# A change to a kernel

A Trainium2 kernel in raw Bass. Each change is traced through the code before it is run; then its result is given, and at the end why.

## The inputs

From the reference program:

~~~python
kernel_name = 'mk_adaln_ffn_d2_seqx_r4_a31d63'
~~~

The reference program's inputs, by name, type and shape:

~~~text
x: float32 [32, 64, 1024]
itok_B_0_15: int32 [32]
L0_cond_weights: float32 [16, 64, 64]
L0_ffn_w12: float32 [2048, 1024]
L0_ffn_b12: float32 [2048]
L0_ffn_w3: float32 [1024, 1024]
L0_ffn_b3: float32 [1024]
L1_cond_W: float32 [1024, 1024]
L1_cond_lora_A: float32 [16, 1024, 16]
L1_cond_lora_B: float32 [16, 16, 1024]
L1_ffn_W_org: float32 [1024, 1024]
L1_ffn_lora_down: float32 [8, 1024, 64]
L1_ffn_lora_up: float32 [8, 64, 1024]
L1_ffn_lora_keys: float32 [8, 128]
L1_ffn_Wq: float32 [128, 1024]
~~~

## The kernel

This version passes the check below. Parts that the changes do not touch are left out, as marked.

~~~python
from contextlib import ExitStack
import concourse.bass as bass
from concourse import mybir
from concourse.alu_op_type import AluOpType as ALU
F32 = mybir.dt.float32
F32R = mybir.dt.float32r
I32 = mybir.dt.int32
ACT = mybir.ActivationFunctionType
AX_X = mybir.AxisListType.X
P = 128
B, S, D = 32, 64, 1024
K = D // P
HALVES = 2
TOK = B * S // HALVES
TN = 512
TILES = TOK // TN
BT = TN // S
BH = TOK // S
PAIRS = BH // 2
RANK = 16
E, ER = 8, 64
KE = E * ER // P
NCOND = 16
COND = 0
UPGATE = COND + PAIRS
DOWN = UPGATE + 2 * K
LORA_A = DOWN + K
LINEAR = LORA_A + TILES
EXPERT_IN = LINEAR + K
FINAL = EXPERT_IN + KE
UNITS = FINAL + K + K // 2
USES = UNITS // 2
LOADS = USES - 1
BANK_USES = [22, 22, 21, 21, 2, 2]
FULLS = [22, 4, 21, 0, 1]
USE_UPGATE, USE_DOWN, USE_LINEAR, USE_EXPERT = 0, 8, 12, 16
USE_FINAL = [18, 18, 17, 17]
EXPERT_BANK = [0, 2, 4, 0]
EXPERT_USE = [16, 16, 1, 17]
EXPERT_FILL = [17, 17, 1, 18]
FINAL_FILL = [19, 1, 18]
KEY = 128
SCORE_SCALE = 1.0 / (S * KEY ** 0.5)
USE_XR = 0
def build(nc, x_pairs, x_t, idx, cond_w, w_upgate, b_upgate, w_down, b_down,
          w_linear, lora_a, lora_b, w_org, exp_in, exp_out, keys_t, wq_t, out_t):
    with ExitStack() as ctx:
        def sb(name, shape, dt=F32):
            return ctx.enter_context(nc.sbuf_tensor(name, shape, dt))
        def sem(name):
            return ctx.enter_context(nc.semaphore(name))
        even_hi, even_lo = sb("even_hi", [P, K, TOK], F32R), sb("even_lo", [P, K, TOK], F32R)
        odd_hi, odd_lo = sb("odd_hi", [P, K, TOK], F32R), sb("odd_lo", [P, K, TOK], F32R)
        inner = sb("inner", [P, 2, KE, TOK], F32R)
        g_hi, g_lo = inner[:, 0], inner[:, 1]
        xr = inner[:, :, 0]
        bs = inner[:, :, 1, 0:2 * TILES * P].rearrange("p h (s t m) -> p h s t m", s=2, t=TILES)
        w_hi, w_lo = sb("w_hi", [P, 2, K, P], F32R), sb("w_lo", [P, 2, K, P], F32R)
        w_raw = sb("w_raw", [P, 2, K * P])
        gathered = sb("gathered", [P, TILES, D])
        mix_hi, mix_lo = sb("mix_hi", [P, PAIRS, P], F32R), sb("mix_lo", [P, PAIRS, P], F32R)
        work = sb("work", [P, 4, TN])
        idx_sb = sb("idx_sb", [1, B], I32)
        b_up_sb = sb("b_up_sb", [P, 2 * K])
        b_dn_sb = sb("b_dn_sb", [P, K])
        keys_sb = sb("keys_sb", [P, E])
        mask = sb("mask", [P, BT])
        ident = sb("ident", [BH, BH])
        y_sum = sb("y_sum", [P, K, BH])
        q_sb = sb("q_sb", [P, BH])
        smax, sbias = sb("smax", [BH, 1]), sb("sbias", [BH, 1])
        ssum, sinv = sb("ssum", [BH, 1]), sb("sinv", [BH, 1])
        sexp = sb("sexp", [BH, E])
        coef_rows = sb("coef_rows", [BH, E, ER])
        coef = sb("coef", [P, KE, BH])
        banks = ctx.enter_context(nc.psum_tensor("banks", [P, 8, TN], F32))
        mixed = [banks[:, 4:6, :].rearrange("p a (c m) -> p (a c) m", m=P),
                 banks[:, 6:8, :].rearrange("p a (c m) -> p (a c) m", m=P)]
        router = banks[:, 7, :]
        small_loaded = sem("small_loaded")
        idx_loaded = sem("idx_loaded")
        mix_zeroed = sem("mix_zeroed")
        consts_made = sem("consts_made")
        raw_loaded = [sem(f"raw_loaded{s}") for s in range(2)]
        a_gathered = [sem(f"a_gathered{s}") for s in range(2)]
        w_hi_done = [sem(f"w_hi_done{s}") for s in range(2)]
        w_ready = [sem(f"w_ready{s}") for s in range(2)]
        unit_done = [sem(f"unit_done{s}") for s in range(2)]
        cond_gathered = sem("cond_gathered")
        mix_hi_done = sem("mix_hi_done")
        mix_ready = sem("mix_ready")
        b_gathered = sem("b_gathered")
        b_hi_done = sem("b_hi_done")
        b_split = sem("b_split")
        wq_loaded = sem("wq_loaded")
        mixed_hi_done = sem("mixed_hi_done")
        mixed_free = [sem(f"mixed_free{j}") for j in range(2)]
        bank_full = [sem(f"bank_full{b}") for b in range(5)]
        bank_free = [sem(f"bank_free{b}") for b in range(6)]
        gated_hi_done = [sem(f"gated_hi_done{t}") for t in range(TILES)]
        gated_ready = [sem(f"gated_ready{t}") for t in range(TILES)]
        xres_loaded = [sem(f"xres_loaded{t}") for t in range(TILES)]
        x1_hi_done = [sem(f"x1_hi_done{t}") for t in range(TILES)]
# ... lines 104 to 109 left out
        q_full = sem("q_full")
# ... lines 111 to 121 left out
        stored = [sem(f"stored{b}") for b in range(4)]
        passed = sem("passed")
        FIRST = 1
        def start_from_one(eng, semaphores):
            for semaphore in semaphores:
                eng.sem_inc(semaphore, FIRST)
        def wait_alone(eng, semaphore, count):
            eng.wait_ge(semaphore, count)
            eng.sem_inc(passed, 1)
        def use(h, u):
            return h * USES + u
        def load_count(h, pair, gather_seen):
            return h * LOADS + pair + 1 - gather_seen
        def tok(t):
            return slice(t * TN, (t + 1) * TN)
        def wait_group(eng, h, b, s, fills, pair):
            if b % 2 == 0:
                eng.wait_ge(bank_full[b], h * FULLS[b] + fills)
            else:
                eng.wait_ge(unit_done[s], FIRST + use(h, pair) + 1)
        def in_order(unit):
            return unit.rearrange("p k m -> p (k m)")
        def as_gathered(raw):
            return raw.rearrange("p (b k r) -> p b k r", k=K, r=RANK)
        def of_gather(unit):
            return unit.rearrange("p k (b r) -> p b k r", r=RANK)
        def chunk(buf, k, t):
            return buf[:, bass.ds(k, 1), tok(t)].rearrange("p a n -> p (a n)")
        def sync_engine(sp):
            sp.dma_start(idx_sb[:, :], idx).then_inc(idx_loaded, 16)
            sp.wait_ge(idx_loaded, 16)
            def load(h, pair, s, src, seen):
                sp.wait_ge(w_ready[s], FIRST + use(h, pair))
                sp.dma_start(w_raw[:, s, :], src).then_inc(raw_loaded[s], 16)
            def half(h):
                wait_alone(sp, q_full, FIRST + h)
                with sp.Fori(0, PAIRS) as pair:
                    for j in range(2):
                        v = sp.value_load(idx_sb[0:1, bass.ds(h * BH + pair * 2 + j, 1)],
                                          min_val=0, max_val=NCOND - 1)
                        sp.dma_start(gathered[j * S:(j + 1) * S, 0, bass.ds(pair * S, S)],
                                     cond_w[v]).then_inc(cond_gathered, 16)
                with sp.Fori(0, PAIRS // 2) as i:
                    for s in range(2):
                        load(h, COND // 2 + i, s, x_pairs[h * PAIRS + i * 2 + s], 0)
                wait_alone(sp, mix_ready, 2 * h + 2)
                wait_alone(sp, b_split, FIRST + h * K)
                for b in range(BH):
                    v = sp.value_load(idx_sb[0:1, bass.ds(h * BH + b, 1)], min_val=0, max_val=NCOND - 1)
                    r = (b % BT) * RANK
                    sp.dma_start(gathered[r:r + RANK, b // BT, :], lora_b[v]).then_inc(b_gathered, 16)
                with sp.Fori(0, K) as m:
                    for s in range(2):
                        load(h, UPGATE // 2 + m, s, w_upgate[m * 2 + s], 0)
                with sp.Fori(0, K // 2) as i:
                    for s in range(2):
                        load(h, DOWN // 2 + i, s, w_down[i * 2 + s], 0)
                for t in range(TILES):
                    wait_alone(sp, w_ready[t], FIRST + use(h, LORA_A // 2))
                    with sp.Fori(0, BT) as b:
                        v = sp.value_load(idx_sb[0:1, bass.ds(h * BH + t * BT + b, 1)],
                                          min_val=0, max_val=NCOND - 1)
                        sp.dma_start(w_raw[:, t, bass.ds(b * P, P)], lora_a[v]).then_inc(a_gathered[t], 16)
                with sp.Fori(0, K // 2) as i:
                    for s in range(2):
                        load(h, LINEAR // 2 + i, s, w_linear[i * 2 + s], 1)
                for s in range(2):
                    load(h, EXPERT_IN // 2, s, exp_in[s], 1)
                sp.wait_ge(b_split, FIRST + (h + 1) * K)
                sp.dma_start(gathered[:, 0, :], wq_t).then_inc(wq_loaded, 16)
                for s in range(2):
                    load(h, EXPERT_IN // 2 + 1, s, exp_in[2 + s], 1)
                with sp.Fori(0, 2) as q:
                    srcs = [w_org[q * 4], w_org[q * 4 + 1], exp_out[q * 2],
                            w_org[q * 4 + 2], w_org[q * 4 + 3], exp_out[q * 2 + 1]]
                    for j, src in enumerate(srcs):
                        load(h, FINAL // 2 + q * 3 + j // 2, j % 2, src, 1)
            with sp.Fori(0, HALVES) as h:
                half(h)
            load(HALVES, 0, 0, x_pairs[0], 0)
        def pool_engine(pool):
            start_from_one(pool, stored)
            for dst, src in ((b_up_sb, b_upgate), (b_dn_sb, b_down), (keys_sb, keys_t)):
                pool.dma_start(dst[:, :], src).then_inc(small_loaded, 16)
            pool.memset(mask[:, :], 1.0).then_inc(consts_made, 1)
            pool.memset(ident[:, :], 0.0).then_inc(consts_made, 1)
            pool.wait_ge(consts_made, 2)
            pool.affine_select(out=mask[:, :], in_=mask[:, :], compare_op=ALU.is_ge, fill=0.0, base=0,
                               pattern=[[-RANK, BT]], channel_multiplier=1).then_inc(consts_made, 1)
            pool.wait_ge(consts_made, 3)
            pool.affine_select(out=mask[:, :], in_=mask[:, :], compare_op=ALU.is_ge, fill=0.0, base=RANK - 1,
                               pattern=[[RANK, BT]], channel_multiplier=-1).then_inc(consts_made, 1)
            pool.affine_select(out=ident[:, :], in_=ident[:, :], compare_op=ALU.not_equal, fill=1.0, base=0,
                               pattern=[[-1, BH]], channel_multiplier=1).then_inc(consts_made, 1)
            def load_xres(h, n, t):
                pool.dma_start(work[:, t, :], x_t[n, :, bass.ds(h * TOK + t * TN, TN)]).then_inc(
                    xres_loaded[t], 16)
            def half(h):
                for t in range(TILES):
                    pool.wait_ge(bank_free[2 + t], FIRST + h * BANK_USES[2] + USE_DOWN)
                    load_xres(h, 0, t)
                with pool.Fori(0, K // 2 - 1) as i:
                    for j in range(2):
                        for t in range(TILES):
                            b = 2 * j + t
                            pool.wait_ge(bank_free[b], FIRST + h * BANK_USES[b] + USE_DOWN + i + 1)
                            load_xres(h, i * 2 + j + 1, t)
                for t in range(TILES):
                    pool.wait_ge(bank_free[t], FIRST + h * BANK_USES[t] + USE_DOWN + K // 2)
                    load_xres(h, K - 1, t)
                with pool.Fori(0, K // 2) as i:
                    for b in range(4):
                        pool.wait_ge(out_ready[b], h * (K // 2) + i + 1)
                        pool.dma_start(out_t[i * 2 + b // 2, :, bass.ds(h * TOK + (b % 2) * TN, TN)],
                                       work[:, b, :]).then_inc(out_stored[b], 16)
                    for b in range(4):
                        pool.wait_ge(out_stored[b], (h * (K // 2) + i + 1) * 16)
                        pool.sem_inc(stored[b], 1)
            with pool.Fori(0, HALVES) as h:
                half(h)
        def tensor_engine(pe):
            start_from_one(pe, unit_done + [q_full])
            def product(out, stat_hi, stat_lo, mov_hi, mov_lo, start, stop):
                pe.matmul(out, stat_hi, mov_hi, start=start, stop=False)
                pe.matmul(out, stat_hi, mov_lo, start=False, stop=False)
                return pe.matmul(out, stat_lo, mov_hi, start=False, stop=stop)
            def chunks(b, s, hi, lo, t, count=K, tile0=0, start=True, stop=True, last_wait=None):
                for k in range(count):
                    if k == count - 1 and last_wait is not None:
                        last_wait()
                    last = product(banks[:, b, :], w_hi[:, s, tile0 + k, :], w_lo[:, s, tile0 + k, :],
                                   hi[:, k, tok(t)], lo[:, k, tok(t)],
                                   start and k == 0, stop and k == count - 1)
                return last
            def half(h):
                wait_alone(pe, mix_ready, 2 * h + 2)
                with pe.Fori(0, PAIRS // 2) as i:
                    for j in range(2):
                        pe.wait_ge(w_ready[j], FIRST + use(h, COND // 2 + i) + 1)
                        pe.wait_ge(mixed_free[j], FIRST + h * (PAIRS // 2) + i)
                        mh = mix_hi[:, bass.ds(i * 2 + j, 1), :].rearrange("p a m -> p (a m)")
                        ml = mix_lo[:, bass.ds(i * 2 + j, 1), :].rearrange("p a m -> p (a m)")
                        for c in range(K):
                            last = product(mixed[j][:, c, :], w_hi[:, j, c, :], w_lo[:, j, c, :], mh, ml,
                                           True, True)
                        last.then_inc(unit_done[j], 1)
                for j in range(2):
                    wait_alone(pe, mixed_free[j], FIRST + (h + 1) * (PAIRS // 2))
                with pe.Fori(0, K) as m:
                    for s in range(2):
                        pe.wait_ge(w_ready[s], FIRST + use(h, UPGATE // 2 + m) + 1)
                        for t in range(TILES):
                            b = 2 * s + t
                            pe.wait_ge(bank_free[b], FIRST + h * BANK_USES[b] + USE_UPGATE + m)
                            chunks(b, s, even_hi, even_lo, t).then_inc(unit_done[s] if t else bank_full[b], 1)
                with pe.Fori(0, K // 2) as i:
                    for s in range(2):
                        pe.wait_ge(w_ready[s], FIRST + use(h, DOWN // 2 + i) + 1)
                        for t in range(TILES):
                            b = 2 * s + t
                            pe.wait_ge(bank_free[b], FIRST + h * BANK_USES[b] + USE_DOWN + i)
                            pe.wait_ge(gated_ready[t], h * K + K - 1)
                            chunks(b, s, odd_hi, odd_lo, t,
                                   last_wait=lambda: pe.wait_ge(gated_ready[t], h * K + K),
                                   ).then_inc(unit_done[s] if t else bank_full[b], 1)
                for t in range(TILES):
                    pe.wait_ge(w_ready[t], FIRST + use(h, LORA_A // 2) + 1)
                    pe.wait_ge(x1_ready[t], h * K + K - 1)
                    chunks(4 + t, t, even_hi, even_lo, t,
                           last_wait=lambda: pe.wait_ge(x1_ready[t], h * K + K),
                           ).then_inc(unit_done[t], 1)
                with pe.Fori(0, K // 2) as i:
                    for s in range(2):
                        pe.wait_ge(w_ready[s], FIRST + use(h, LINEAR // 2 + i) + 1)
                        for t in range(TILES):
                            b = 2 * s + t
                            pe.wait_ge(bank_free[b], FIRST + h * BANK_USES[b] + USE_LINEAR + i)
                            chunks(b, s, even_hi, even_lo, t, stop=False)
                            pe.wait_ge(xr_ready[t], h + 1)
                            product(banks[:, b, :], bs[:, 0, s, t], bs[:, 1, s, t], xr[:, 0, tok(t)],
                                    xr[:, 1, tok(t)], False, True).then_inc(unit_done[s] if t else bank_full[b], 1)
                for e in range(KE):
                    s = e % 2
                    pe.wait_ge(w_ready[s], FIRST + use(h, EXPERT_IN // 2 + e // 2) + 1)
                    for t in range(TILES):
                        b = EXPERT_BANK[e] + t
                        if e in (0, 1, 3):
                            pe.wait_ge(bank_free[b], FIRST + h * BANK_USES[b] + EXPERT_USE[e])
                        pe.wait_ge(bank_free[t], FIRST + h * BANK_USES[t] + USE_EXPERT)
                        chunks(b, s, odd_hi, odd_lo, t,
                               last_wait=lambda: pe.wait_ge(bank_free[2 + t], FIRST + h * BANK_USES[2] + USE_EXPERT),
                               ).then_inc(unit_done[s] if t else bank_full[b], 1)
                        if e == 1 and t == 0:
                            pe.wait_ge(q_copied, h + 1)
                            pe.wait_ge(small_loaded, 48)
                            pe.matmul(router[0:BH, 32:32 + E], q_sb[:, :], keys_sb[:, :],
                                      start=True, stop=True).then_inc(scores_full, 1)
                    if e == 0:
                        pe.wait_ge(wq_loaded, (h + 1) * 16)
                        for k in range(K):
                            last = pe.matmul(router[:, 0:BH], gathered[:, 0, k * P:(k + 1) * P],
                                             y_sum[:, k, :], start=(k == 0), stop=(k == K - 1))
                        last.then_inc(q_full, 1)
                    if e == 1:
                        pe.wait_ge(rows_done, h + 1)
                        pe.wait_ge(consts_made, 5)
                        for k in range(KE):
                            rows = coef_rows[:, 2 * k:2 * k + 2, :].rearrange("b e r -> b (e r)")
                            last = pe.matmul(router[:, 64 + k * BH:64 + (k + 1) * BH], rows, ident[:, :],
                                             start=True, stop=True)
                        last.then_inc(coef_full, 1)
                with pe.Fori(0, 2) as q:
                    for j in range(6):
                        s = j % 2
                        pe.wait_ge(w_ready[s], FIRST + use(h, FINAL // 2 + q * 3 + j // 2) + 1)
                        if j % 3 < 2:
                            for t in range(TILES):
                                b = 2 * (j % 3) + t
                                pe.wait_ge(bank_free[b], FIRST + h * BANK_USES[b] + USE_FINAL[b] + q * 2 + j // 3)
                                last = chunks(b, s, odd_hi, odd_lo, t, stop=False)
                            if t == TILES - 1:
                                last.then_inc(unit_done[s], 1)
                        else:
                            for b in range(4):
                                pe.wait_ge(g_ready[b % 2], (h + 1) * KE)
                                last = chunks(b, s, g_hi, g_lo, b % 2, count=KE, tile0=KE * (b // 2),
                                              start=False)
                                last.then_inc(unit_done[s] if b == 3 else bank_full[b], 1)
            with pe.Fori(0, HALVES) as h:
                half(h)
        def scalar_engine(act):
            def split(h, pair, s, seen=0, gather=False):
                if gather:
                    act.wait_ge(a_gathered[s], (h + 1) * BT * 16)
                else:
                    act.wait_ge(raw_loaded[s], load_count(h, pair, seen) * 16)
                act.wait_ge(unit_done[s], FIRST + use(h, pair))
                raw, hi = w_raw[:, s, :], w_hi[:, s, :, :]
                act.copy(of_gather(hi) if gather else in_order(hi), as_gathered(raw) if gather else raw
                         ).then_inc(w_hi_done[s], 1)
            def half(h):
                act.wait_ge(mix_zeroed, 1)
                act.wait_ge(cond_gathered, (h + 1) * BH * 16)
                for j in range(2):
                    r = slice(j * S, (j + 1) * S)
                    act.copy(mix_hi[r, :, r], gathered[r, 0, 0:PAIRS * S].rearrange("p (a d) -> p a d", a=PAIRS)
                             ).then_inc(mix_hi_done, 1)
                act.wait_ge(bank_free[3], FIRST + h * BANK_USES[3])
                with act.Fori(0, PAIRS // 2) as i:
                    for j in range(2):
                        split(h, COND // 2 + i + j, 1 - j)
                        act.wait_ge(unit_done[j], FIRST + use(h, COND // 2 + i) + 1)
                        act.copy(even_hi[:, :, bass.ds((i * 2 + j) * P, P)], mixed[j]).then_inc(mixed_hi_done, 1)
                act.wait_ge(small_loaded, 48)
                for t in range(TILES):
                    act.wait_ge(stored[t], FIRST + h * (K // 2))
                with act.Fori(0, K) as m:
                    split(h, UPGATE // 2 + m, 1)
                    for t in range(TILES):
                        wait_group(act, h, t, 0, USE_UPGATE + m + 1, UPGATE // 2 + m)
                        act.sem_inc(passed, 1)
                        act.activation(work[:, t, :], banks[:, t, :], ACT.Silu,
                                       bias=b_up_sb[:, bass.ds(m, 1)]).then_inc(bank_free[t], 1)
                    split(h, UPGATE // 2 + m + 1, 0)
                    for t in range(TILES):
                        act.wait_ge(bank_free[2 + t], FIRST + h * BANK_USES[2] + USE_UPGATE + m + 1)
                        act.copy(chunk(odd_hi, m, t),
                                 work[:, 2 + t, :]).then_inc(gated_hi_done[t], 1)
                def down(i, last):
                    for s in range(2):
                        if s == 0:
                            split(h, DOWN // 2 + i, 1)
                        else:
                            split(h, DOWN // 2 + i + 1, 0, gather=last)
                        for t in range(TILES):
                            b = 2 * s + t
                            act.wait_ge(bank_free[b], FIRST + h * BANK_USES[b] + USE_DOWN + i + 1)
                            act.copy(chunk(even_hi, i * 2 + s, t),
                                     work[:, 2 + t, :]).then_inc(x1_hi_done[t], 1)
                with act.Fori(0, K // 2 - 1) as i:
                    down(i, False)
                down(K // 2 - 1, True)
                def split_linear(pair, s, n):
                    act.wait_ge(unit_done[s], FIRST + use(h, pair))
                    act.copy(bs[:, 0, s], gathered[:, :, bass.ds(n * P, P)]).then_inc(b_hi_done, 1)
                    split(h, pair, s, seen=1)
                act.wait_ge(b_gathered, (h + 1) * BH * 16)
                split(h, LORA_A // 2, 1, gather=True)
                for t in range(TILES):
                    if t == 1:
                        split_linear(LINEAR // 2, 0, 0)
                    act.wait_ge(bank_free[4 + t], FIRST + h * BANK_USES[4] + USE_XR + 1)
                    act.copy(xr[:, 0, tok(t)], work[:, 2 + t, :]).then_inc(xr_hi_done[t], 1)
                def linear(i, last):
                    for s in range(2):
# ... lines 417 to 422 left out
                        for t in range(TILES):
                            b = 2 * s + t
                            wait_group(act, h, b, s, USE_LINEAR + i + 1, LINEAR // 2 + i)
                            act.copy(chunk(odd_hi, i * 2 + s, t),
                                     banks[:, b, :]).then_inc(y_hi_done[t], 1)
                with act.Fori(0, K // 2 - 1) as i:
                    linear(i, False)
# ... lines 430 to 435 left out
                def expert_hi(e):
                    for t in range(TILES):
                        b = EXPERT_BANK[e] + t
                        act.wait_ge(bank_free[b], FIRST + h * BANK_USES[b] + EXPERT_USE[e] + 1)
                        act.copy(g_hi[:, e, tok(t)], work[:, 2 + t, :]).then_inc(g_hi_done[t], 1)
                expert_hi(0)
                split(h, EXPERT_IN // 2 + 1, 1, seen=1)
                expert_hi(1)
                split(h, FINAL // 2, 0, seen=1)
                expert_hi(2)
                expert_hi(3)
                with act.Fori(0, 2) as q:
                    for j in range(1, 7):
                        split(h, FINAL // 2 + q * 3 + j // 2, j % 2, seen=1)
            split(0, 0, 0)
            with act.Fori(0, HALVES) as h:
                half(h)
        def vector_engine(dve):
            start_from_one(dve, w_ready + [b_split] + mixed_free + bank_free)
            def lo(out, value, hi):
                return dve.tensor_tensor(out, value, hi.bitcast(F32), ALU.subtract)
            def split(h, pair, s, gather=False):
                dve.wait_ge(w_hi_done[s], use(h, pair) + 1)
                view, raw = (of_gather, as_gathered(w_raw[:, s, :])) if gather else (in_order, w_raw[:, s, :])
                lo(view(w_lo[:, s, :, :]), raw, view(w_hi[:, s, :, :])).then_inc(w_ready[s], 1)
            dve.memset(mix_hi[:, :, :].bitcast(F32), 0.0).then_inc(mix_zeroed, 1)
            dve.memset(mix_lo[:, :, :].bitcast(F32), 0.0).then_inc(mix_zeroed, 1)
            dve.wait_ge(mix_zeroed, 2)
            def half(h):
                for j in range(2):
                    dve.wait_ge(mix_hi_done, 2 * h + j + 1)
                    r = slice(j * S, (j + 1) * S)
                    lo(mix_lo[r, :, r], gathered[r, 0, 0:PAIRS * S].rearrange("p (a d) -> p a d", a=PAIRS),
                       mix_hi[r, :, r]).then_inc(mix_ready, 1)
                with dve.Fori(0, PAIRS // 2) as i:
                    for j in range(2):
                        split(h, COND // 2 + i + j, 1 - j)
                        dve.wait_ge(mixed_hi_done, h * PAIRS + i * 2 + j + 1)
                        cols = bass.ds((i * 2 + j) * P, P)
                        lo(even_lo[:, :, cols], mixed[j], even_hi[:, :, cols]).then_inc(mixed_free[j], 1)
                dve.wait_ge(small_loaded, 48)
                for t in range(TILES):
                    wait_alone(dve, stored[2 + t], FIRST + h * (K // 2))
                with dve.Fori(0, K) as m:
                    split(h, UPGATE // 2 + m, 1)
                    split(h, UPGATE // 2 + m + 1, 0)
                    for t in range(TILES):
                        dve.wait_ge(bank_free[t], FIRST + h * BANK_USES[t] + USE_UPGATE + m + 1)
                        wait_group(dve, h, 2 + t, 1, USE_UPGATE + m + 1, UPGATE // 2 + m)
                        dve.scalar_tensor_tensor(out=work[:, 2 + t, :], in0=banks[:, 2 + t, :],
                                                 scalar=b_up_sb[:, bass.ds(m + K, 1)], in1=work[:, t, :],
                                                 op0=ALU.add, op1=ALU.mult).then_inc(bank_free[2 + t], 1)
                        dve.wait_ge(gated_hi_done[t], h * K + m + 1)
                        lo(chunk(odd_lo, m, t), work[:, 2 + t, :], chunk(odd_hi, m, t)).then_inc(
                            gated_ready[t], 1)
                def down(i, last):
                    for s in range(2):
                        split(h, DOWN // 2 + i + s, 1 - s, gather=last and s == 1)
                        for t in range(TILES):
# ... lines 495 to 497 left out
                            dve.scalar_tensor_tensor(out=work[:, 2 + t, :], in0=banks[:, b, :],
                                                     scalar=b_dn_sb[:, bass.ds(n, 1)], in1=work[:, t, :],
                                                     op0=ALU.add, op1=ALU.add).then_inc(bank_free[b], 1)
                            dve.wait_ge(x1_hi_done[t], h * K + n + 1)
                            lo(chunk(even_lo, n, t), work[:, 2 + t, :], chunk(even_hi, n, t)).then_inc(
                                x1_ready[t], 1)
                with dve.Fori(0, K // 2 - 1) as i:
                    down(i, False)
                down(K // 2 - 1, True)
                def split_linear(pair, s, n):
                    dve.wait_ge(b_hi_done, h * K + n + 1)
                    lo(bs[:, 1, s], gathered[:, :, bass.ds(n * P, P)], bs[:, 0, s]).then_inc(b_split, 1)
                    split(h, pair, s)
                split(h, LORA_A // 2, 1, gather=True)
# ... lines 512 to 558 left out
                def expert(e):
                    for t in range(TILES):
                        b = EXPERT_BANK[e] + t
                        wait_group(dve, h, b, e % 2, EXPERT_FILL[e], EXPERT_IN // 2 + e // 2)
                        dve.tensor_tensor(work[:, 2 + t, :].rearrange("p (b n) -> p b n", n=S),
                                          banks[:, b, :].rearrange("p (b n) -> p b n", n=S),
                                          coef[:, e, t * BT:(t + 1) * BT].unsqueeze(2).to_broadcast([P, BT, S]),
                                          ALU.mult).then_inc(bank_free[b], 1)
                        dve.wait_ge(g_hi_done[t], h * KE + e + 1)
                        lo(g_lo[:, e, tok(t)], work[:, 2 + t, :], g_hi[:, e, tok(t)]).then_inc(g_ready[t], 1)
# ... lines 569 to 597 left out
            def _(sp):
                sync_engine(sp)
            @block.gpsimd
            def _(pool):
                pool_engine(pool)
            @block.tensor
            def _(pe):
                tensor_engine(pe)
            @block.scalar
            def _(act):
                scalar_engine(act)
            @block.vector
            def _(dve):
                vector_engine(dve)
def kernel(x, itok_B_0_15, L0_cond_weights, L0_ffn_w12, L0_ffn_b12, L0_ffn_w3, L0_ffn_b3,
# ... lines 613 to 617 left out
    def units(w):
        w = np.asarray(w)
        n = w.shape[1] // P
        return w.reshape(-1, P, n, P).transpose(2, 1, 0, 3).reshape(n, P, -1)
# ... lines 622 to 648 left out
    args = {name: nc.dram_tensor(name + "_in", a.shape, mybir.dt.from_np(a.dtype), kind="ExternalInput").ap()
            for name, a in ins.items()}
    out_t = nc.dram_tensor("out_t", (K, P, B * S), F32, kind="ExternalOutput").ap()
# ... lines 652 to 656 left out
~~~

## The check

Each version is built for the chip and then run in the instruction-level simulator with its race detector on. The run must end, and the outputs must be finite and agree with the reference within bounds. A version can fail by a data race, a semaphore race, a deadlock, NaN or inf, wrong values, a read of memory that it has not written, or a refusal by the build. The simulator fills memory that was never written with NaN and refuses most reads of bytes that still belong to an earlier tile. The race detector takes semaphore waits and drains, with what follows from them, as order. Queue order serves between TensorE's matmuls and transposes, except in the row-tile case below; on another engine it does not order a compute instruction's write after an earlier compute instruction's read, whatever the distance. It also counts as data races, when nothing orders them, two engines on one PSUM bank and 32-partition quadrant, reads included; two matmuls from different row tiles of one tiling mode into one bank and quadrant; and two Pool instructions in which different Q7 cores both read or both write the same 16 partitions, the cores being counted from each operand's start partition. A wait on an engine's compute instruction covers its earlier compute instructions. Most reads of SBUF or PSUM bytes last written under another tensor's name are refused, padding included.

## Change 1, to the kernel above

~~~diff
--- before.py
+++ after.py
@@ -21,8 +21,8 @@
 E, ER = 8, 64
 KE = E * ER // P
 NCOND = 16
-COND = 0
-UPGATE = COND + PAIRS
+SHARE = 6
+UPGATE = 0
 DOWN = UPGATE + 2 * K
 LORA_A = DOWN + K
 LINEAR = LORA_A + TILES
@@ -57,10 +57,12 @@
         bs = inner[:, :, 1, 0:2 * TILES * P].rearrange("p h (s t m) -> p h s t m", s=2, t=TILES)
         w_hi, w_lo = sb("w_hi", [P, 2, K, P], F32R), sb("w_lo", [P, 2, K, P], F32R)
         w_raw = sb("w_raw", [P, 2, K * P])
+        x_raw = sb("x_raw", [P, 2, K * P])
         gathered = sb("gathered", [P, TILES, D])
-        mix_hi, mix_lo = sb("mix_hi", [P, PAIRS, P], F32R), sb("mix_lo", [P, PAIRS, P], F32R)
+        x_slots = [x_raw[:, 0, :], x_raw[:, 1, :], gathered[:, 0, :], gathered[:, 1, :]]
+        mix = sb("mix", [P, PAIRS, P])
         work = sb("work", [P, 4, TN])
-        idx_sb = sb("idx_sb", [1, B], I32)
+        idx_sb = sb("idx_sb", [1, B + BH], I32)
         b_up_sb = sb("b_up_sb", [P, 2 * K])
         b_dn_sb = sb("b_dn_sb", [P, K])
         keys_sb = sb("keys_sb", [P, E])
@@ -74,27 +76,27 @@
         coef_rows = sb("coef_rows", [BH, E, ER])
         coef = sb("coef", [P, KE, BH])
         banks = ctx.enter_context(nc.psum_tensor("banks", [P, 8, TN], F32))
-        mixed = [banks[:, 4:6, :].rearrange("p a (c m) -> p (a c) m", m=P),
-                 banks[:, 6:8, :].rearrange("p a (c m) -> p (a c) m", m=P)]
+        mixed = [banks[:, 4 + 2 * j:6 + 2 * j, :].rearrange("p a (c m) -> p (a c) m", m=P) for j in range(2)]
         router = banks[:, 7, :]
         small_loaded = sem("small_loaded")
         idx_loaded = sem("idx_loaded")
         mix_zeroed = sem("mix_zeroed")
         consts_made = sem("consts_made")
         raw_loaded = [sem(f"raw_loaded{s}") for s in range(2)]
+        x_loaded = [sem(f"x_loaded{c}") for c in range(4)]
         a_gathered = [sem(f"a_gathered{s}") for s in range(2)]
         w_hi_done = [sem(f"w_hi_done{s}") for s in range(2)]
         w_ready = [sem(f"w_ready{s}") for s in range(2)]
         unit_done = [sem(f"unit_done{s}") for s in range(2)]
         cond_gathered = sem("cond_gathered")
-        mix_hi_done = sem("mix_hi_done")
-        mix_ready = sem("mix_ready")
+        cond_begun = sem("cond_begun")
         b_gathered = sem("b_gathered")
         b_hi_done = sem("b_hi_done")
         b_split = sem("b_split")
         wq_loaded = sem("wq_loaded")
-        mixed_hi_done = sem("mixed_hi_done")
-        mixed_free = [sem(f"mixed_free{j}") for j in range(2)]
+        mixed_full = [sem(f"mixed_full{j}") for j in range(2)]
+        h_hi_done = sem("h_hi_done")
+        h_ready = [sem(f"h_ready{j}") for j in range(2)]
         bank_full = [sem(f"bank_full{b}") for b in range(5)]
         bank_free = [sem(f"bank_free{b}") for b in range(6)]
         gated_hi_done = [sem(f"gated_hi_done{t}") for t in range(TILES)]
@@ -147,35 +149,37 @@
             return unit.rearrange("p k (b r) -> p b k r", r=RANK)
         def chunk(buf, k, t):
             return buf[:, bass.ds(k, 1), tok(t)].rearrange("p a n -> p (a n)")
+        def gather_mixing(eng, half, js, semaphore, pairs=(0, PAIRS)):
+            with eng.Fori(*pairs) as pair:
+                for j in js:
+                    v = eng.value_load(idx_sb[0:1, bass.ds(half * BH + pair * 2 + j, 1)],
+                                       min_val=0, max_val=NCOND - 1)
+                    r = slice(j * S, (j + 1) * S)
+                    eng.dma_start(mix[r, bass.ds(pair, 1), r].rearrange("p a m -> p (a m)"),
+                                  cond_w[v]).then_inc(semaphore, 16)
         def sync_engine(sp):
-            sp.dma_start(idx_sb[:, :], idx).then_inc(idx_loaded, 16)
-            sp.wait_ge(idx_loaded, 16)
+            sp.dma_start(idx_sb[:, 0:B], idx).then_inc(idx_loaded, 16)
+            sp.dma_start(idx_sb[:, B:B + BH], idx[:, 0:BH]).then_inc(idx_loaded, 16)
+            sp.wait_ge(idx_loaded, 32)
+            sp.wait_ge(mix_zeroed, 1)
+            gather_mixing(sp, 0, (0, 1), cond_begun, (SHARE, PAIRS))
             def load(h, pair, s, src, seen):
                 sp.wait_ge(w_ready[s], FIRST + use(h, pair))
                 sp.dma_start(w_raw[:, s, :], src).then_inc(raw_loaded[s], 16)
             def half(h):
                 wait_alone(sp, q_full, FIRST + h)
-                with sp.Fori(0, PAIRS) as pair:
-                    for j in range(2):
-                        v = sp.value_load(idx_sb[0:1, bass.ds(h * BH + pair * 2 + j, 1)],
-                                          min_val=0, max_val=NCOND - 1)
-                        sp.dma_start(gathered[j * S:(j + 1) * S, 0, bass.ds(pair * S, S)],
-                                     cond_w[v]).then_inc(cond_gathered, 16)
-                with sp.Fori(0, PAIRS // 2) as i:
-                    for s in range(2):
-                        load(h, COND // 2 + i, s, x_pairs[h * PAIRS + i * 2 + s], 0)
-                wait_alone(sp, mix_ready, 2 * h + 2)
                 wait_alone(sp, b_split, FIRST + h * K)
-                for b in range(BH):
-                    v = sp.value_load(idx_sb[0:1, bass.ds(h * BH + b, 1)], min_val=0, max_val=NCOND - 1)
-                    r = (b % BT) * RANK
-                    sp.dma_start(gathered[r:r + RANK, b // BT, :], lora_b[v]).then_inc(b_gathered, 16)
+                with sp.Fori(0, PAIRS // 4) as q:
+                    for c in range(4):
+                        sp.wait_ge(mixed_full[c % 2], FIRST + h * (PAIRS // 2) + q * (1 + c // 2))
+                        sp.dma_start(x_slots[c], x_pairs[h * PAIRS + q * 4 + c]).then_inc(x_loaded[c], 16)
                 with sp.Fori(0, K) as m:
                     for s in range(2):
                         load(h, UPGATE // 2 + m, s, w_upgate[m * 2 + s], 0)
                 with sp.Fori(0, K // 2) as i:
                     for s in range(2):
                         load(h, DOWN // 2 + i, s, w_down[i * 2 + s], 0)
+                sp.wait_ge(idx_loaded, 32)
                 for t in range(TILES):
                     wait_alone(sp, w_ready[t], FIRST + use(h, LORA_A // 2))
                     with sp.Fori(0, BT) as b:
@@ -198,9 +202,12 @@
                         load(h, FINAL // 2 + q * 3 + j // 2, j % 2, src, 1)
             with sp.Fori(0, HALVES) as h:
                 half(h)
-            load(HALVES, 0, 0, x_pairs[0], 0)
+            load(HALVES, 0, 0, w_upgate[0], 0)
         def pool_engine(pool):
             start_from_one(pool, stored)
+            pool.wait_ge(idx_loaded, 32)
+            pool.wait_ge(mix_zeroed, 1)
+            gather_mixing(pool, 0, (1,), cond_gathered, (0, SHARE))
             for dst, src in ((b_up_sb, b_upgate), (b_dn_sb, b_down), (keys_sb, keys_t)):
                 pool.dma_start(dst[:, :], src).then_inc(small_loaded, 16)
             pool.memset(mask[:, :], 1.0).then_inc(consts_made, 1)
@@ -217,6 +224,13 @@
                 pool.dma_start(work[:, t, :], x_t[n, :, bass.ds(h * TOK + t * TN, TN)]).then_inc(
                     xres_loaded[t], 16)
             def half(h):
+                for j in range(2):
+                    wait_alone(pool, mixed_full[j], FIRST + (h + 1) * (PAIRS // 2))
+                for b in range(BH):
+                    v = pool.value_load(idx_sb[0:1, bass.ds(h * BH + b, 1)], min_val=0, max_val=NCOND - 1)
+                    r = (b % BT) * RANK
+                    pool.dma_start(gathered[r:r + RANK, b // BT, :], lora_b[v]).then_inc(b_gathered, 16)
+                gather_mixing(pool, h + 1, (0, 1), cond_gathered)
                 for t in range(TILES):
                     pool.wait_ge(bank_free[2 + t], FIRST + h * BANK_USES[2] + USE_DOWN)
                     load_xres(h, 0, t)
@@ -240,7 +254,7 @@
             with pool.Fori(0, HALVES) as h:
                 half(h)
         def tensor_engine(pe):
-            start_from_one(pe, unit_done + [q_full])
+            start_from_one(pe, unit_done + mixed_full + [q_full])
             def product(out, stat_hi, stat_lo, mov_hi, mov_lo, start, stop):
                 pe.matmul(out, stat_hi, mov_hi, start=start, stop=False)
                 pe.matmul(out, stat_hi, mov_lo, start=False, stop=False)
@@ -254,24 +268,24 @@
                                    start and k == 0, stop and k == count - 1)
                 return last
             def half(h):
-                wait_alone(pe, mix_ready, 2 * h + 2)
-                with pe.Fori(0, PAIRS // 2) as i:
-                    for j in range(2):
-                        pe.wait_ge(w_ready[j], FIRST + use(h, COND // 2 + i) + 1)
-                        pe.wait_ge(mixed_free[j], FIRST + h * (PAIRS // 2) + i)
-                        mh = mix_hi[:, bass.ds(i * 2 + j, 1), :].rearrange("p a m -> p (a m)")
-                        ml = mix_lo[:, bass.ds(i * 2 + j, 1), :].rearrange("p a m -> p (a m)")
-                        for c in range(K):
-                            last = product(mixed[j][:, c, :], w_hi[:, j, c, :], w_lo[:, j, c, :], mh, ml,
-                                           True, True)
-                        last.then_inc(unit_done[j], 1)
-                for j in range(2):
-                    wait_alone(pe, mixed_free[j], FIRST + (h + 1) * (PAIRS // 2))
+                wait_alone(pe, cond_gathered, (h * BH + SHARE) * 16)
+                with pe.Fori(0, PAIRS // 4) as q:
+                    for c in range(4):
+                        j, i = c % 2, q * 2 + c // 2
+                        pe.wait_ge(x_loaded[c], (h * (PAIRS // 4) + q + 1) * 16)
+                        pe.wait_ge(h_ready[j], FIRST + h * (PAIRS // 2) + i)
+                        matrix = mix[:, bass.ds(q * 4 + c, 1), :].rearrange("p a m -> p (a m)")
+                        for k in range(K):
+                            last = pe.matmul(mixed[j][:, k, :], x_slots[c][:, k * P:(k + 1) * P], matrix,
+                                             start=True, stop=True)
+                        last.then_inc(mixed_full[j], 1)
                 with pe.Fori(0, K) as m:
                     for s in range(2):
                         pe.wait_ge(w_ready[s], FIRST + use(h, UPGATE // 2 + m) + 1)
                         for t in range(TILES):
                             b = 2 * s + t
+                            for j in range(2):
+                                pe.wait_ge(h_ready[j], FIRST + h * (PAIRS // 2) + (t + 1) * (PAIRS // 4))
                             pe.wait_ge(bank_free[b], FIRST + h * BANK_USES[b] + USE_UPGATE + m)
                             chunks(b, s, even_hi, even_lo, t).then_inc(unit_done[s] if t else bank_full[b], 1)
                 with pe.Fori(0, K // 2) as i:
@@ -347,34 +361,29 @@
                                 last = chunks(b, s, g_hi, g_lo, b % 2, count=KE, tile0=KE * (b // 2),
                                               start=False)
                                 last.then_inc(unit_done[s] if b == 3 else bank_full[b], 1)
+            pe.wait_ge(cond_begun, (2 * PAIRS - SHARE) * 16)
             with pe.Fori(0, HALVES) as h:
                 half(h)
         def scalar_engine(act):
             def split(h, pair, s, seen=0, gather=False):
+                raw = w_raw[:, s, :]
                 if gather:
                     act.wait_ge(a_gathered[s], (h + 1) * BT * 16)
                 else:
                     act.wait_ge(raw_loaded[s], load_count(h, pair, seen) * 16)
                 act.wait_ge(unit_done[s], FIRST + use(h, pair))
-                raw, hi = w_raw[:, s, :], w_hi[:, s, :, :]
+                hi = w_hi[:, s, :, :]
                 act.copy(of_gather(hi) if gather else in_order(hi), as_gathered(raw) if gather else raw
                          ).then_inc(w_hi_done[s], 1)
             def half(h):
-                act.wait_ge(mix_zeroed, 1)
-                act.wait_ge(cond_gathered, (h + 1) * BH * 16)
-                for j in range(2):
-                    r = slice(j * S, (j + 1) * S)
-                    act.copy(mix_hi[r, :, r], gathered[r, 0, 0:PAIRS * S].rearrange("p (a d) -> p a d", a=PAIRS)
-                             ).then_inc(mix_hi_done, 1)
                 act.wait_ge(bank_free[3], FIRST + h * BANK_USES[3])
                 with act.Fori(0, PAIRS // 2) as i:
                     for j in range(2):
-                        split(h, COND // 2 + i + j, 1 - j)
-                        act.wait_ge(unit_done[j], FIRST + use(h, COND // 2 + i) + 1)
-                        act.copy(even_hi[:, :, bass.ds((i * 2 + j) * P, P)], mixed[j]).then_inc(mixed_hi_done, 1)
+                        act.wait_ge(mixed_full[j], FIRST + h * (PAIRS // 2) + i + 1)
+                        act.copy(even_hi[:, :, bass.ds((i * 2 + j) * P, P)], mixed[j]).then_inc(h_hi_done, 1)
+                for t in range(TILES):
+                    act.wait_ge(stored[t], FIRST + h * (K // 2))
                 act.wait_ge(small_loaded, 48)
-                for t in range(TILES):
-                    act.wait_ge(stored[t], FIRST + h * (K // 2))
                 with act.Fori(0, K) as m:
                     split(h, UPGATE // 2 + m, 1)
                     for t in range(TILES):
@@ -447,35 +456,31 @@
                 with act.Fori(0, 2) as q:
                     for j in range(1, 7):
                         split(h, FINAL // 2 + q * 3 + j // 2, j % 2, seen=1)
+            act.wait_ge(idx_loaded, 32)
+            act.wait_ge(mix_zeroed, 1)
+            gather_mixing(act, 0, (0,), cond_begun, (0, SHARE))
             split(0, 0, 0)
             with act.Fori(0, HALVES) as h:
                 half(h)
         def vector_engine(dve):
-            start_from_one(dve, w_ready + [b_split] + mixed_free + bank_free)
+            start_from_one(dve, w_ready + [b_split] + h_ready + bank_free)
             def lo(out, value, hi):
                 return dve.tensor_tensor(out, value, hi.bitcast(F32), ALU.subtract)
             def split(h, pair, s, gather=False):
                 dve.wait_ge(w_hi_done[s], use(h, pair) + 1)
-                view, raw = (of_gather, as_gathered(w_raw[:, s, :])) if gather else (in_order, w_raw[:, s, :])
+                raw = w_raw[:, s, :]
+                view, raw = (of_gather, as_gathered(raw)) if gather else (in_order, raw)
                 lo(view(w_lo[:, s, :, :]), raw, view(w_hi[:, s, :, :])).then_inc(w_ready[s], 1)
-            dve.memset(mix_hi[:, :, :].bitcast(F32), 0.0).then_inc(mix_zeroed, 1)
-            dve.memset(mix_lo[:, :, :].bitcast(F32), 0.0).then_inc(mix_zeroed, 1)
-            dve.wait_ge(mix_zeroed, 2)
+            dve.memset(mix[:, :, :], 0.0).then_inc(mix_zeroed, 1)
             def half(h):
-                for j in range(2):
-                    dve.wait_ge(mix_hi_done, 2 * h + j + 1)
-                    r = slice(j * S, (j + 1) * S)
-                    lo(mix_lo[r, :, r], gathered[r, 0, 0:PAIRS * S].rearrange("p (a d) -> p a d", a=PAIRS),
-                       mix_hi[r, :, r]).then_inc(mix_ready, 1)
                 with dve.Fori(0, PAIRS // 2) as i:
                     for j in range(2):
-                        split(h, COND // 2 + i + j, 1 - j)
-                        dve.wait_ge(mixed_hi_done, h * PAIRS + i * 2 + j + 1)
+                        dve.wait_ge(h_hi_done, h * PAIRS + i * 2 + j + 1)
                         cols = bass.ds((i * 2 + j) * P, P)
-                        lo(even_lo[:, :, cols], mixed[j], even_hi[:, :, cols]).then_inc(mixed_free[j], 1)
+                        lo(even_lo[:, :, cols], mixed[j], even_hi[:, :, cols]).then_inc(h_ready[j], 1)
+                for t in range(TILES):
+                    wait_alone(dve, stored[2 + t], FIRST + h * (K // 2))
                 dve.wait_ge(small_loaded, 48)
-                for t in range(TILES):
-                    wait_alone(dve, stored[2 + t], FIRST + h * (K // 2))
                 with dve.Fori(0, K) as m:
                     split(h, UPGATE // 2 + m, 1)
                     split(h, UPGATE // 2 + m + 1, 0)
~~~

### Trace

1. Hunks in order.
   - The COND units leave the w stream and UPGATE becomes 0.
   - `x_raw`, `x_slots` (two in `x_raw`, two in `gathered`) and a plain F32 `mix` appear, and `idx_sb` widens to 48.
   - New semaphores are `x_loaded[4]`, `cond_begun`, `mixed_full[2]`, `h_hi_done` and `h_ready[2]`. `mix_ready`, `mix_hi_done`, `mixed_hi_done` and `mixed_free` go.
   - `gather_mixing` is issued by SP, ACT and Pool.
   - SP loads x into four slots, then the w units.
   - Pool takes over the lora_b gathers and the next half's mixing gathers.
   - PE mixes with fp32 matmuls into banks 4-7 and adds `h_ready` waits in UPGATE.
   - ACT and DVE drop the mix split and the COND splits. ACT keeps `split(0, 0, 0)` before its loop.

2. Constants: K=8, PAIRS=8, BH=16, KE=4. UPGATE=0, DOWN=16, LORA_A=24, LINEAR=26, EXPERT_IN=34, FINAL=38, UNITS=50, USES=25, LOADS=24. `unit_done[0]` per half gets 8+4+1+4+2+6 = 25 increments, which matches USES.

3. Space: `x_raw` adds 8192 bytes per partition, the two mix tensors of 4096 become one, and `idx_sb` adds 64. Net growth is 4160 bytes. The large tensors give 217088 and the small ones about 3.3 KiB, so about 220.4 KB. The earlier version held about 216.3 KB and was built. The 224 KiB that the Trainium skill's SBUF page gives as active is 229376 bytes; less the DMA scratch, which this kernel sets to 8192 with `dynamic_dma_scratch_size`, about 221,000 are left, so this stays inside, narrowly.

4. Are the mixing gathers counted rightly? `cond_begun` gets 4 DMAs from SP (pairs 6, 7, both j) and 6 from ACT (j=0), so 160. PE waits (16-6)*16 = 160, the total. `cond_gathered` gets 6 from Pool, 96, and PE waits (0+6)*16 = 96; for h=1 it waits 352 = 96+256. Each wait is a full total with no later DMA issued yet, since the next gather stands behind `mixed_full`. The counts hold.

5. Who writes `mix` before it is read? DVE memsets it, and the three issuers wait `mix_zeroed` 1. Every diagonal block is gathered: j=0 pairs 0-5 by ACT, j=1 pairs 0-5 by Pool, pairs 6-7 by SP. The gather for half 2 reads `idx_sb` columns 32 to 47, filled by the second idx DMA and covered by `idx_loaded` 32. No unwritten read.

6. Does `gathered` clash between its users? x slots 2 and 3 are loaded after `q_full` FIRST+h and `b_split` FIRST+8h, so wq and lora_b readers are done. Pool's lora_b waits `mixed_full` FIRST+4(h+1) on both j, after PE's last read of the slots. The wq load waits `b_split`. Ordered.

7. The removed `mix_ready` wait on PE also put PE's half 1 behind DVE's half 0. Are banks 4 and 5 still protected? PE waits `g_ready[t]` at (h+1)*4 in FINAL, and DVE increments it after its reads of bank 4+t. The exact router copies are left out, but `coef` feeds those expert multiplies. This place closes on the `g_ready` wait.

8. Slot reuse in the SP loop: the wait is `FIRST + h * (PAIRS // 2) + q * (1 + c // 2)`. At h=0, q=0 it is 1 for all c. At q=1 it is 2 for c=0 and c=1, and 3 for c=2 and c=3. Slot 2's reader in q=0 is i=1, j=0, whose increment takes `mixed_full[0]` from 2 to 3. The value is exactly right for reuse.

9. Can that value 3 be reached? Take the first half from the start. PE has started `mixed_full`, `unit_done` and `q_full` at 1; DVE has started `h_ready`, `w_ready`, `b_split` and `bank_free` at 1.
   - SP passes `q_full` 1 and `b_split` 1 and issues slots 0 to 3 for q=0.
   - PE: c=0 needs `x_loaded[0]` 16 and `h_ready[0]` 1, runs, and `mixed_full[0]` becomes 2. c=1 does the same with j=1, and `mixed_full[1]` becomes 2.
   - SP q=1: c=0 and c=1 need 2, and both are issued.
   - PE c=2: j=0, i=1, so `pe.wait_ge(h_ready[j], FIRST + h * (PAIRS // 2) + i)` needs `h_ready[0]` ≥ 2.
   - SP q=1, c=2 needs `mixed_full[0]` ≥ 3, which only PE c=2 gives.

10. Who raises `h_ready[0]` to 2? The only printed increment is DVE's `lo(even_lo..., mixed[j], ...)`, after `dve.wait_ge(h_hi_done, 1)`. `h_hi_done` comes from ACT's copy of `mixed[j]` inside `half(h)`. ACT's program before it is: `idx_loaded`, `mix_zeroed`, six gathers, then `split(0, 0, 0)`, then the loop.

11. Does `split(0, 0, 0)` pass? It waits `raw_loaded[0]` ≥ load_count(0,0,0)*16 = (0+0+1-0)*16 = 16. `raw_loaded[0]` is incremented only by SP's `load`. The first `load` in SP's stream with s=0 is `load(h, UPGATE // 2 + m, s, w_upgate[m * 2 + s], 0)`, which stands after the whole x loop. SP executes its waits in stream order and is held at q=1, c=2. In the earlier code the same split was fed by the first x_pairs load into `w_raw` slot 0, which stood ahead of anything needing ACT's copies; now that load carries a w_upgate unit behind the x loop.

12. The cycle: SP (q=1, c=2) waits for `mixed_full[0]` 3 from PE; PE (c=2) waits for `h_ready[0]` 2 from DVE; DVE waits for `h_hi_done` 1 (its own opening split, if it stands in the left-out lines, would wait on ACT as well); ACT waits for `raw_loaded[0]` 16 from SP. Pool cannot help: it increments none of these four. No timing changes it.

13. The same shape stands at the half boundary. ACT's last `split` (pair 22+3 = 25, s=0) needs load count 25, which is SP's h=1 UPGATE load, again behind the x loop. The first half is stopped long before that.

14. Remaining places, briefly. UPGATE's tile 0 needs both `h_ready` at FIRST+2, which covers blocks 0 to 3, columns 0 to 511. Tile 1 needs FIRST+4. The matmul operands `x_slots[c]` and `mix` are both F32 in SBUF and the output is 128 columns within one bank, which is legal.

15. Weighing: the counts, banks and reuse waits close. The four-engine cycle of step 12 is met on every schedule, in the first half, before any output. It rests entirely on printed lines; the left-out lines of DVE and ACT cannot feed `raw_loaded[0]`, since that increment belongs to SP's weight loads. The forecast is a hang with SP, PE, DVE and ACT waiting on one another.

Verdict before the run: it deadlocks (chance of passing: 3 in 100).

### Result

The version deadlocked.

~~~text
DeadlockException: Deadlock detected!
simulate(): machine quiescent with 6 timeline(s) still parked — deadlock:
  Core 0: ACT waits for SP, SP waits for PE, PE waits for DVE, DVE waits for ACT.
  The program has branches, so an instruction said to be still to come may never run.
  Core 0: ACT is stuck at I-2307 (EventSemaphore, just before kernel.py:376): raw_loaded0 (Sem104) is 0 and must be >= 16. SP I-199 (DMACopy, kernel.py:168) would add 16, but comes 10 instructions after I-3599, where SP is stuck; 8 more instructions would add to it.
  Core 0: SP is stuck at I-3599 (FusedRegOps, just before kernel.py:175): mixed_full0 (Sem124) is 2 and must be >= 3. PE I-1106 (Matmult, kernel.py:279) adds 1 on each pass of its loop, and PE is stuck in that loop at I-3708; 1 more instruction would add to it.
  Core 0: PE is stuck at I-3708 (FusedRegOps, just before kernel.py:279): h_ready0 (Sem127) is 1 and must be >= 2. DVE I-2871 (TensorTensor, kernel.py:468) would add 1, but comes 8 instructions after I-2851, where DVE is stuck.
  Core 0: DVE is stuck at I-2851 (TensorTensor, kernel.py:468): w_hi_done0 (Sem112) is 0 and must be >= 1. ACT I-2308 (TensorCopy, kernel.py:376) would add 1, but comes 2 instructions after I-2307, where ACT is stuck; 11 more instructions would add to it.
  Core 0: PL is stuck at I-519 (EventSemaphore, just before kernel.py:230): mixed_full0 (Sem124) is 2 and must be >= 5. PE I-1106 (Matmult, kernel.py:279) adds 1 on each pass of its loop, and PE is stuck in that loop at I-3708; 1 more instruction would add to it.
~~~

## Trying a fix

Steps 11 and 12 found this cycle: `raw_loaded0` is 0 of 16 for ACT, `mixed_full0` 2 of 3 for SP, `h_ready0` 1 of 2 for PE, and `w_hi_done0` 0 of 1 holds DVE. Step 13's half-boundary form needs the same cure: pair 0 loaded before the x loop.

~~~diff
--- before.py
+++ after.py
@@ -170,9 +170,11 @@
                 wait_alone(sp, q_full, FIRST + h)
                 wait_alone(sp, b_split, FIRST + h * K)
+                for s in range(2):
+                    load(h, UPGATE // 2, s, w_upgate[s], 0)
                 with sp.Fori(0, PAIRS // 4) as q:
                     for c in range(4):
                         sp.wait_ge(mixed_full[c % 2], FIRST + h * (PAIRS // 2) + q * (1 + c // 2))
                         sp.dma_start(x_slots[c], x_pairs[h * PAIRS + q * 4 + c]).then_inc(x_loaded[c], 16)
-                with sp.Fori(0, K) as m:
+                with sp.Fori(1, K) as m:
                     for s in range(2):
                         load(h, UPGATE // 2 + m, s, w_upgate[m * 2 + s], 0)
~~~

`raw_loaded[0]` now reaches 16 before SP's x loop, and 25*16 before the second half's, so both ACT splits can pass. The hoisted loads wait only for `w_ready` 26 at the boundary, raised by first-half work. Each slot still gets 24 loads per half and no space is added. The remaining risk is a second fault in the gathers or mixing that the early stop hid; the printed waits seem to close those. Chance of passing: 82 in 100.

The patched version passed the check.

The run confirms that loading pair 0 ahead of the x loop cures the deadlock; the patched version was not run on a chip. The patch only issues these loads before the x loop: `raw_loaded[0]` need not have reached its count when that loop starts, and no wait in the loop holds the increment back. The `s=1` load is hoisted too, though no split before the mixing needs it, and no run tested it alone. Given up is some overlap: the second half's first x loads now also stand behind the waits for `w_ready` 26 on both slots. The printed code shows no further place to mend.

## Why change 1 failed

The rule comes from the code: each engine runs its stream in order, so a load that feeds a split must not stand behind a wait that only work after that split can satisfy. The earlier kernel had the same opening split, protected because its first `x_pairs` load waited on none of ACT's copies.

A chip would be harmed too: the Trainium skill's page on debugging hangs lists unsatisfiable semaphore waits as a cause of hangs. Not run on a chip.

The trace in hindsight. The forecast before the run was right, and step 11 decided it.

One detail is off. Step 12 says "DVE waits for `h_hi_done` 1"; the message has DVE at `w_hi_done0`, likely still in an opening split in left-out lines. The step allowed for that in brackets, so the cycle has the same four engines.

The waits of steps 8 and 9 recount correctly. Step 13's second place, load count 25 at the half boundary, is real by the code but was not reached by the failing run; the patched version removes it. Step 7 leaned partly on left-out router copies. The space sum of step 3 caused no refusal by the build.

To carry over. When a load that feeds a pre-loop or one-ahead split is moved behind another loop in one engine's stream, follow that loop's waits around the other engines and check that none needs the split's own engine to get past it.
